# Moving the bias load from the GpSimd DMA queue to the sync DMA queue, and merging the first x load into one call

A Trainium2 kernel in raw Bass, reviewed for correctness before it was run.

## The reference

~~~python
import numpy as np
import jax
import jax.numpy as jnp
def _softmax(x, axis=-1):
    return jax.nn.softmax(x, axis=axis)
def _gelu(x):
    return jax.nn.gelu(x, approximate=True)
def _silu(x):
    return jax.nn.silu(x)
def _sigmoid(x):
    return jax.nn.sigmoid(x)
def _layernorm(x, axis=-1, eps=1e-05):
    m = jnp.mean(x, axis=axis, keepdims=True)
    v = jnp.var(x, axis=axis, keepdims=True)
    return (x - m) / jnp.sqrt(v + eps)
def _scatter_add(tgt, idx, src, axis=0):
    return tgt.at[idx].add(src)
def _segment_sum(src, seg, n):
    return jax.ops.segment_sum(src, seg, n)
kernel_name = 'mk_rec_standalone_d1_rec_r8_546657'
def setup_inputs(seed: int=0):
    np.random.seed(seed)
    _w = jnp.asarray
    def _rec_inputs():
        import jax
        import jax.numpy as jnp
        _rk = jax.random.key(seed)
        r_x = jax.random.randint(jax.random.fold_in(_rk, 1), (512, 6250), 0, 2, jnp.int32)
        return r_x
    r_x = _rec_inputs()
    def _L0_rec_setup():
        import jax, jax.numpy as jnp
        import numpy as np
        B, VOCAB, F = (512, 6250, 64)
        key = jax.random.key(seed)
        k1, k2 = jax.random.split(key, 2)
        x = jax.random.randint(k1, (B, VOCAB), 0, 2, dtype=jnp.int32)
        V = jax.random.normal(k2, (VOCAB, F), dtype=jnp.float32) * 0.05
        bias = jnp.zeros((VOCAB, 1), dtype=jnp.float32)
        g_bias = jnp.zeros((), dtype=jnp.float32)
        return {'x': x, 'V': V, 'bias': bias, 'g_bias': g_bias}
    _L0_rec_all = _L0_rec_setup()
    _L0_rec_in = {k: v for k, v in _L0_rec_all.items() if k in ('V', 'bias', 'g_bias')}
    del _L0_rec_all
    return {'r_x': r_x, 'L0_rec_V': _L0_rec_in['V'], 'L0_rec_bias': _L0_rec_in['bias'], 'L0_rec_g_bias': _L0_rec_in['g_bias']}
def reference(r_x, L0_rec_V, L0_rec_bias, L0_rec_g_bias):
    import jax
    import jax.numpy as jnp
    def _L0_rec_ref(x, V, bias, g_bias):
        import jax, jax.numpy as jnp
        import numpy as np
        B, VOCAB, F = (512, 6250, 64)
        xf = x.astype(V.dtype)
        xv = xf @ V
        sum_sq = jnp.sum(xv * xv, axis=-1)
        sq_sum = xf @ jnp.sum(V * V, axis=-1)
        second_order = 0.5 * (sum_sq - sq_sum)
        linear = g_bias + xf @ bias
        return linear + second_order[:, None]
    y = _L0_rec_ref(r_x, L0_rec_V, L0_rec_bias, L0_rec_g_bias)
    return y
_drawn_inputs = setup_inputs
def setup_inputs(seed=0):
    import zlib
    import numpy as np
    out = dict(_drawn_inputs(seed))
    spreads = {'L0_rec_bias': (0.0, 0.1)}
    factors = {}
    for name, (base, spread) in spreads.items():
        noise = np.random.default_rng([zlib.crc32(name.encode()), seed]).standard_normal(out[name].shape)
        drawn = base * np.exp(spread * noise) if base else spread * noise
        out[name] = jnp.asarray(drawn.astype(out[name].dtype))
    for name, factor in factors.items():
        out[name] = (out[name] * factor).astype(out[name].dtype)
    return out
~~~

## The kernel before

This version passed the check below.

~~~python
import concourse.bass as bass
from concourse import mybir
from contextlib import ExitStack
def factorization_machine(nc, x, V, bias, g_bias, out):
    fp32 = mybir.dt.float32
    bf16 = mybir.dt.bfloat16
    fp8 = mybir.dt.float8e4
    i32 = mybir.dt.int32
    u32 = mybir.dt.uint32
    ALU = mybir.AluOpType
    ACT = mybir.ActivationFunctionType
    AX = mybir.AxisListType
    B, K = x.shape
    F = V.shape[1]
    P = 128
    S = 32
    QUAD = 4
    W = QUAD * S
    NQ = P // S
    T = B // P
    GT = P // S
    G = B // S
    NC = -(-K // P)
    ND = NC // QUAD
    Q = NC * S
    QW = Q // QUAD
    OVER = NQ * Q - K
    START = [i * Q for i in range(NQ - 1)] + [K - Q]
    assert NC == QUAD * ND + 1 and OVER < S and T == QUAD
    E = F + 1
    PARTS = 3
    STRIDE = F + 2
    TOP_BITS = 0xC0C0C0C0
    PAIR = 2
    J = PAIR * QUAD
    W2 = PAIR * W
    NS = ND // PAIR
    HALF = ND // 2
    PIECES = [(t, 0, ND) for t in range(T - 2)] + [(T - 2, 0, HALF), (T - 2, HALF, ND), (T - 1, 0, 6), (T - 1, 6, 10), (T - 1, 10, ND)]
    FIRST_PIECE = list(range(T - 1)) + [T]
    TURNS = []
    for k, (t, d0, d1) in enumerate(PIECES):
        cuts = [0, 1, 3] if (t, d0) == (T - 1, 0) else list(range(d0 // PAIR, d1 // PAIR, 3)) + [d1 // PAIR]
        for s, end in zip(cuts, cuts[1:]):
            TURNS += [(k, t, s, end, [h]) for h in range(PAIR)]
    LAST_TURN = [max(u for u, turn in enumerate(TURNS) if turn[1] == t) for t in range(T)]
    ODD_BEHIND = LAST_TURN[:T - 1] + [LAST_TURN[T - 2] + 4]
    V_LOADS = [(0, 4), (4, 8), (8, 12)]
    CHECKS = [(t, 0, ND, [t]) for t in range(T - 2)] + [(T - 2, 0, HALF, [T - 2]), (T - 2, HALF, ND, [T - 1]), (T - 1, 0, 6, [T]), (T - 1, 10, ND, [T + 2])]
    CHECKED = sum(W * (d1 - d0) + (S if d0 == 0 else 0) for _, d0, d1, _ in CHECKS)
    NP = ND // 2
    NL = len(V_LOADS)
    def chunks(d0, d1):
        return QUAD * d0, QUAD * d1 + (d1 == ND)
    ctx = ExitStack()
    with ctx:
        def sb(name, shape, dt):
            return ctx.enter_context(nc.sbuf_tensor(name, shape, dt))
        def ps(name, shape):
            return ctx.enter_context(nc.psum_tensor(name, shape, fp32))
        def sem(name):
            return ctx.enter_context(nc.semaphore(name))
        x_all = sb("x_all", [P, G * Q], i32)
        x_words = x_all[:, 0:G * QW].bitcast(u32).rearrange("p (t g w) -> p t g w", t=T, g=GT)
        x_turned = x_all[:, G * QW:G * QW + T * ND * P].bitcast(u32).rearrange("p (t d b) -> p t d b", t=T, d=ND)
        x_in = x_all[:, :].rearrange("p (g l) -> p g l", g=G)
        odd_cast = sb("odd_cast", [P, T, GT, S], bf16)
        odd_turned = sb("odd_turned", [P, T, GT, S], bf16)
        v_in = sb("v_in", [P, NC, F], fp32)
        v_rest = sb("v_rest", [P, NC, F], fp32)
        v_sq = sb("v_sq", [P, NC, F], fp32)
        wall = sb("wall", [P, NC, PARTS, STRIDE], bf16)
        bias_in = sb("bias_in", [P, W2], fp32)
        bias_turned = sb("bias_turned", [P, J, S], fp32)
        bias_odd = sb("bias_odd", [P, S], fp32)
        w_sum = sb("w_sum", [P, NC], fp32)
        w_all = sb("w_all", [P, NC], fp32)
        w_rest = sb("w_rest", [P, NC], fp32)
        ones = sb("ones", [P, P], fp32)
        g_in = sb("g_in", [1, PARTS, E], fp32)
        table_in = sb("table_in", [P, 1], fp32)
        xv = sb("xv", [P, T, E], fp32)
        xv_sq = sb("xv_sq", [P, F], fp32)
        y_sb = sb("y_sb", [P, T], fp32)
        seen = sb("seen", [P, GT * S * PAIR], u32)
        seen_any = sb("seen_any", [P, 1], fp32)
        minus_half = sb("minus_half", [P, 1], fp32)
        from_half = sb("from_half", [P, len(CHECKS)], fp32)
        general = sb("general", [1, 1], i32)
        scratch = v_sq[:, :, :].rearrange("p n f -> p (n f)")
        gen_float = scratch[:, 0:B].rearrange("p (g c) -> p g c", g=G)
        gen_turned = scratch[:, B:2 * B]
        gen_weights = scratch[:, 2 * B:2 * B + E]
        gen_sum = scratch[:, 3 * B:3 * B + T * E]
        squares = scratch.bitcast(bf16).rearrange("p (g l) -> p g l", g=GT)
        xv_ps = [ps(f"xv_ps{t}", [P, PARTS, E]) for t in range(T)]
        foreign_ps = ps("foreign_ps", [1, 1])
        gen_ps = ps("gen_ps", [P, T * E])
        g_ps = ps("g_ps", [P, 1])
        x_landed = [sem(f"x_landed{k}") for k in range(len(PIECES))]
        v_landed = [sem(f"v_landed{n}") for n in range(NL)]
        odd_landed = sem("odd_landed")
        bias_landed = sem("bias_landed")
        g_landed = sem("g_landed")
        bias_cleared = sem("bias_cleared")
        overlap_cleared = sem("overlap_cleared")
        bias_cut = sem("bias_cut")
        g_cleared = sem("g_cleared")
        consts_set = sem("consts_set")
        table_loaded = sem("table_loaded")
        bias_turned_ready = sem("bias_turned_ready")
        high_placed = sem("high_placed")
        rest_ready = sem("rest_ready")
        mid_placed = sem("mid_placed")
        low_placed = sem("low_placed")
        v_squared = sem("v_squared")
        v_summed = sem("v_summed")
        w_ready = sem("w_ready")
        w_rest_ready = sem("w_rest_ready")
        w_placed = sem("w_placed")
        odd_cast_ready = sem("odd_cast_ready")
        odd_turned_ready = sem("odd_turned_ready")
        x_turned_ready = sem("x_turned_ready")
        x_seen = sem("x_seen")
        masked = sem("masked")
        multiplied = sem("multiplied")
        xv_ready = sem("xv_ready")
        y_ready = sem("y_ready")
        seen_ready = sem("seen_ready")
        half_squared = sem("half_squared")
        foreign_summed = sem("foreign_summed")
        general_ready = sem("general_ready")
        out_done = sem("out_done")
        gen_x_landed = sem("gen_x_landed")
        gen_float_ready = sem("gen_float_ready")
        gen_turned_ready = sem("gen_turned_ready")
        gen_weights_ready = sem("gen_weights_ready")
        gen_multiplied = sem("gen_multiplied")
        gen_added = sem("gen_added")
        g_spread = sem("g_spread")
        g_added = sem("g_added")
        V_COUNT = 16 * NQ
        def load_v(queue, n, quarters):
            d0, d1 = V_LOADS[n]
            for i in quarters:
                queue.dma_start(
                    v_in[S * i:S * i + S, QUAD * d0:QUAD * d1, :].rearrange("c (s j) f -> c s (j f)", j=J),
                    V[START[i] + S + d0 * W:START[i] + S + d1 * W, :].rearrange("(s c j) f -> c s (j f)", c=S, j=J)
                ).then_inc(v_landed[n], 16)
        def load_odd(queue):
            for i in range(NQ):
                queue.dma_start(v_in[S * i:S * i + S, NC - 1, :], V[START[i]:START[i] + S, :]).then_inc(odd_landed, 16)
        def load_bias(queue):
            queue.dma_start(bias_in[0:1, W2 - S:W2], bias[0:S, :].rearrange("l o -> o l")).then_inc(bias_landed, 16)
            queue.dma_start(bias_in[1:1 + NS, :], bias[S:Q, :].rearrange("(s l) o -> s (l o)", l=W2)
                            ).then_inc(bias_landed, 16)
            for i in range(1, NQ):
                queue.dma_start(bias_in[S * i:S * i + 1 + NS, :],
                                bias[START[i] + S - W2:START[i] + Q, :].rearrange("(s l) o -> s (l o)", l=W2)
                                ).then_inc(bias_landed, 16)
        def load_x(queue, k, quarters=range(NQ)):
            t, d0, d1 = PIECES[k]
            lo, hi = (S + d0 * W if d0 else 0), S + d1 * W
            rows = x.rearrange("(g r m) l -> m r g l", r=S, m=T)[t]
            for i in quarters:
                queue.dma_start(x_words[S * i:S * i + S, t, :, lo // QUAD:hi // QUAD].bitcast(fp8),
                                rows[:, :, START[i] + lo:START[i] + hi]).then_inc(x_landed[k], 16)
        def gen_steps(loop, step):
            with loop(0, NS) as s:
                for j in range(J):
                    step(s * J + j, x_in[:, :, bass.ds(s * W2 + S, W2)].rearrange("p g (c j) -> p j g c", j=J)[:, j],
                         s * J + j)
            step(NC - 1, x_in[:, :, 0:S], NC - 1)
        def halves(words):
            return words.bitcast(bf16).rearrange("p (e h) -> p h e", h=2)[:, 1]
        def v_part(tile, n):
            a, b = chunks(2 * n, 2 * n + 2)
            return tile[:, a:b, :]
        def upper(tile, n):
            a, b = chunks(2 * n, 2 * n + 2)
            return tile[:, a:b, :].bitcast(bf16).rearrange("p n (f h) -> p h n f", h=2)[:, 1]
        def placed(n, part):
            a, b = chunks(2 * n, 2 * n + 2)
            return wall[:, a:b, part, 0:F]
        block = ctx.enter_context(nc.Block())
        @block.sync
        def _(sp):
            for n in range(NL):
                load_v(sp, n, (0, 1))
            load_odd(sp)
            sp.wait_ge(g_cleared, 1)
            sp.dma_start(g_in[:, 0, F:E], g_bias.rearrange("(a b) -> a b", b=1)).then_inc(g_landed, 16)
            y_out = out.rearrange("(p m) o -> p (m o)", m=T)
            sp.wait_ge(y_ready, T)
            sp.dma_start(y_out, y_sb[:, :]).then_inc(out_done, 16)
            sp.wait_ge(general_ready, 1)
            with sp.If(sp.value_load(general[0:1, 0:1], min_val=0, max_val=1) > 0):
                for m in range(T):
                    rows = x.rearrange("(g r m) l -> m r g l", r=S, m=T)[m]
                    for i in range(NQ):
                        sp.dma_start(x_in[S * i:S * i + S, GT * m:GT * m + GT, :],
                                     rows[:, :, START[i]:START[i] + Q]).then_inc(gen_x_landed, 16)
                sp.wait_ge(y_ready, 2 * T)
                sp.dma_start(y_out, y_sb[:, :]).then_inc(out_done, 16)
                sp.wait_ge(out_done, 32)
            sp.wait_ge(out_done, 16)
        @block.gpsimd
        def _(pool):
            def place_low(n):
                pool.wait_ge(rest_ready, n + 1)
                nc.gpsimd.tensor_tensor(placed(n, 2), v_part(v_rest, n), upper(v_rest, n), ALU.subtract
                                        ).then_inc(low_placed, 1)
            def cast_odd(t):
                pool.wait_ge(x_landed[FIRST_PIECE[t]], 16 * NQ)
                nc.gpsimd.tensor_copy(odd_cast[:, t, :, :], x_words[:, t, :, 0:S // QUAD].bitcast(fp8)).then_inc(odd_cast_ready, 1)
            load_x(pool, 0, (0,))
            pool.wait_ge(bias_cleared, 1)
            load_bias(pool)
            load_x(pool, 0, (1, 2, 3))
            place_low(0)
            place_low(1)
            load_x(pool, 1)
            place_low(2)
            place_low(3)
            load_x(pool, 2)
            place_low(4)
            place_low(5)
            cast_odd(0)
            load_x(pool, 3)
            cast_odd(1)
            load_x(pool, 4)
            load_x(pool, 5)
            load_x(pool, 6)
            cast_odd(2)
            cast_odd(3)
        @block.scalar
        def _(act):
            for n in range(NL):
                load_v(act, n, (2, 3))
            act.wait_ge(consts_set, 2)
            nc.scalar.activation(table_in[:, :], ones[:, 0:1], ACT.Square).then_inc(table_loaded, 1)
            def square_and_place_high(n):
                act.wait_ge(v_landed[n // 2], V_COUNT)
                if n == NP - 1:
                    act.wait_ge(overlap_cleared, 1)
                nc.scalar.activation(v_part(v_sq, n), v_part(v_in, n), ACT.Square).then_inc(v_squared, 1)
                nc.scalar.copy(placed(n, 0), upper(v_in, n)).then_inc(high_placed, 1)
            def place_mid(n):
                act.wait_ge(rest_ready, n + 1)
                nc.scalar.copy(placed(n, 1), upper(v_rest, n)).then_inc(mid_placed, 1)
            def place_w(n):
                a, b = chunks(*V_LOADS[n])
                act.wait_ge(w_ready, n + 1 + (n == NL - 1))
                nc.scalar.copy(wall[:, a:b, 0, F], halves(w_all[:, a:b])).then_inc(w_placed, 1)
                act.wait_ge(w_rest_ready, n + 1)
                nc.scalar.copy(wall[:, a:b, 1, F], halves(w_rest[:, a:b])).then_inc(w_placed, 1)
            def check(n):
                t, d0, d1, pieces = CHECKS[n]
                lo, hi = (S + d0 * W if d0 else 0), S + d1 * W
                for k in pieces:
                    act.wait_ge(x_landed[k], 16 * NQ)
                if n:
                    act.wait_ge(half_squared, n)
                nc.scalar.activation(squares[:, :, lo:hi], x_words[:, t, :, lo // QUAD:hi // QUAD].bitcast(fp8), ACT.Square,
                                     bias=minus_half[:, 0:1], accum_out=from_half[:, n:n + 1]).then_inc(half_squared, 1)
            for n in range(NL):
                square_and_place_high(2 * n)
                square_and_place_high(2 * n + 1)
                place_mid(2 * n)
                place_mid(2 * n + 1)
                if n == 1:
                    place_w(0)
                if n:
                    place_w(n)
            act.wait_ge(v_summed, NP)
            for n in range(len(CHECKS)):
                check(n)
            act.wait_ge(general_ready, 1)
            with act.If(act.value_load(general[0:1, 0:1], min_val=0, max_val=1) > 0):
                def step(n, entries, chunk):
                    act.wait_ge(gen_turned_ready, n + 1)
                    nc.scalar.copy(gen_float, entries).then_inc(gen_float_ready, 1)
                act.wait_ge(gen_x_landed, 16 * NQ * T)
                gen_steps(act.Fori, step)
        @block.vector
        def _(dve):
            nc.vector.memset(bias_in[:, :], 0.0).then_inc(bias_cleared, 1)
            nc.vector.memset(ones[:, :], 1.0).then_inc(consts_set, 1)
            nc.vector.memset(minus_half[:, :], -0.5).then_inc(consts_set, 1)
            nc.vector.memset(g_in[:, :, :], 0.0).then_inc(g_cleared, 1)
            def keep_rest(n):
                dve.wait_ge(v_landed[n // 2], V_COUNT)
                if n == NP - 1:
                    dve.wait_ge(overlap_cleared, 1)
                nc.vector.tensor_tensor(v_part(v_rest, n), v_part(v_in, n), upper(v_in, n), ALU.subtract
                                        ).then_inc(rest_ready, 1)
            def sum_squares(n):
                a, b = chunks(2 * n, 2 * n + 2)
                dve.wait_ge(v_squared, n + 1)
                nc.vector.tensor_reduce(w_sum[:, a:b], v_sq[:, a:b, :], AX.X, ALU.add).then_inc(v_summed, 1)
            def weigh(n):
                d0, d1 = V_LOADS[n]
                a, b = chunks(d0, d1)
                if n == 0:
                    dve.wait_ge(bias_turned_ready, 2)
                quads = slice(QUAD * d0, QUAD * d1)
                dve.wait_ge(v_summed, 2 * n + 2)
                if n == NL - 1:
                    nc.vector.scalar_tensor_tensor(w_all[:, NC - 1:NC], w_sum[:, NC - 1:NC], -0.5, bias_odd[:, 0:1],
                                                   ALU.mult, ALU.add).then_inc(w_ready, 1)
                nc.vector.scalar_tensor_tensor(w_all[:, quads].rearrange("p (s j) -> p s j", j=J),
                                               w_sum[:, quads].rearrange("p (s j) -> p s j", j=J), -0.5,
                                               bias_turned[:, :, 1 + d0 // PAIR:1 + d1 // PAIR].rearrange("p j s -> p s j"),
                                               ALU.mult, ALU.add).then_inc(w_ready, 1)
                dve.wait_ge(w_ready, n + 1 + (n == NL - 1))
                nc.vector.tensor_tensor(w_rest[:, a:b], w_all[:, a:b], halves(w_all[:, a:b]), ALU.subtract
                                        ).then_inc(w_rest_ready, 1)
                dve.wait_ge(w_rest_ready, n + 1)
                nc.vector.tensor_tensor(wall[:, a:b, 2, F], w_rest[:, a:b], halves(w_rest[:, a:b]), ALU.subtract
                                        ).then_inc(w_placed, 1)
            def part_words(t, s0, s1):
                return x_words[:, t, :, (S + s0 * W2) // QUAD:(S + s1 * W2) // QUAD]
            def turn(u):
                k, t, s0, s1, words = TURNS[u]
                dve.wait_ge(x_landed[k], 16 * NQ)
                turned = x_turned[:, t, PAIR * s0:PAIR * s1, :].rearrange("p (s d) (g r) -> p d s g r", d=PAIR, r=S)
                entries = part_words(t, s0, s1).rearrange("p g (s c d) -> p d s g c", c=S, d=PAIR)
                nc.vector.transpose(turned[:, words[0]], entries[:, words[0]]).then_inc(x_turned_ready, 1)
            def turn_odd(t):
                dve.wait_ge(odd_cast_ready, t + 1)
                nc.vector.transpose(odd_turned[:, t, :, :], odd_cast[:, t, :, :]).then_inc(odd_turned_ready, 1)
            def combine(t):
                dve.wait_ge(multiplied, t + 1)
                nc.vector.tensor_reduce(xv[:, t, :], xv_ps[t][:, :, :].rearrange("p k e -> p e k"), AX.X, ALU.add
                                        ).then_inc(xv_ready, 1)
                dve.wait_ge(xv_ready, t + 1)
                if t:
                    dve.wait_ge(y_ready, t)
                nc.vector.tensor_tensor_reduce(xv_sq[:, :], xv[:, t, 0:F], xv[:, t, 0:F], 0.5, xv[:, t, F:E],
                                               ALU.mult, ALU.add, y_sb[:, t:t + 1]).then_inc(y_ready, 1)
            last_quarter = S * (NQ - 1)
            keep_rest(0)
            keep_rest(1)
            sum_squares(0)
            sum_squares(1)
            keep_rest(2)
            keep_rest(3)
            sum_squares(2)
            sum_squares(3)
            dve.wait_ge(bias_landed, 16 * (NQ + 1))
            nc.vector.memset(bias_in[last_quarter:last_quarter + 1, W2 - S:W2 - S + OVER], 0.0
                             ).then_inc(bias_cut, 1)
            dve.wait_ge(bias_cut, 1)
            nc.vector.transpose(bias_odd[:, :], bias_in[:, W2 - S:W2]).then_inc(bias_turned_ready, 1)
            nc.vector.transpose(bias_turned[:, :, :], bias_in[:, :].rearrange("p (c j) -> p j c", j=J)
                                ).then_inc(bias_turned_ready, 1)
            weigh(0)
            weigh(1)
            dve.wait_ge(odd_landed, 16 * NQ)
            nc.vector.memset(v_in[last_quarter:last_quarter + OVER, NC - 1, :], 0.0).then_inc(overlap_cleared, 1)
            keep_rest(4)
            keep_rest(5)
            sum_squares(4)
            sum_squares(5)
            weigh(2)
            for t in range(T - 1):
                first = 4 * t
                turn(first)
                turn(first + 1)
                turn(first + 2)
                turn(first + 3)
                turn_odd(t)
                if t:
                    combine(t - 1)
            first = 4 * (T - 1)
            for u in range(first, first + 4):
                turn(u)
            turn_odd(T - 1)
            combine(T - 2)
            turn(first + 4)
            turn(first + 5)
            groups = seen[:, :].rearrange("p (g c) -> p g c", g=GT)
            nc.vector.tensor_tensor(groups, part_words(T - 1, 3, 4), part_words(T - 1, 4, 5), ALU.bitwise_or).then_inc(x_seen, 1)
            turn(first + 6)
            turn(first + 7)
            dve.wait_ge(x_seen, 1)
            nc.vector.tensor_scalar(seen[:, :], seen[:, :], TOP_BITS, None, ALU.bitwise_and).then_inc(masked, 1)
            dve.wait_ge(masked, 1)
            nc.vector.tensor_reduce(seen_any[:, :], seen[:, :], AX.X, ALU.max).then_inc(seen_ready, 1)
            combine(T - 1)
            dve.wait_ge(foreign_summed, 1)
            nc.vector.tensor_scalar(general[0:1, 0:1], foreign_ps[0:1, 0:1], 0.25 * P * GT * CHECKED, None, ALU.not_equal
                                    ).then_inc(general_ready, 1)
            dve.wait_ge(general_ready, 1)
            with dve.If(dve.value_load(general[0:1, 0:1], min_val=0, max_val=1) > 0):
                dve.sem_inc(gen_turned_ready, 1)
                nc.vector.memset(gen_sum, 0.0).then_inc(gen_added, 1)
                dve.wait_ge(gen_added, 1)
                def step(n, entries, chunk):
                    dve.wait_ge(gen_float_ready, n + 1)
                    nc.vector.transpose(gen_turned.rearrange("p (g r) -> p g r", g=G),
                                        gen_float).then_inc(gen_turned_ready, 1)
                    nc.vector.tensor_copy(gen_weights[:, 0:F], v_in[:, bass.ds(chunk, 1), :].rearrange("p n f -> p (n f)")
                                          ).then_inc(gen_weights_ready, 1)
                    nc.vector.tensor_copy(gen_weights[:, F:E], w_all[:, bass.ds(chunk, 1)]).then_inc(gen_weights_ready, 1)
                    dve.wait_ge(gen_multiplied, n + 1)
                    nc.vector.tensor_tensor(gen_sum, gen_sum, gen_ps[:, :], ALU.add).then_inc(gen_added, 1)
                    dve.wait_ge(gen_added, n + 2)
                gen_steps(dve.Fori, step)
                dve.wait_ge(g_spread, 1)
                dve.wait_ge(out_done, 16)
                sums = gen_sum.rearrange("p (t e) -> p t e", t=T)
                nc.vector.tensor_scalar(sums[:, :, F], sums[:, :, F], g_ps[:, 0:1], None, ALU.add).then_inc(g_added, 1)
                dve.wait_ge(g_added, 1)
                for t in range(T):
                    dve.wait_ge(y_ready, T + t)
                    nc.vector.tensor_tensor_reduce(xv_sq[:, :], sums[:, t, 0:F], sums[:, t, 0:F], 0.5, sums[:, t, F:E],
                                                   ALU.mult, ALU.add, y_sb[:, t:t + 1]).then_inc(y_ready, 1)
        @block.tensor
        def _(pe):
            pe.wait_ge(consts_set, 2)
            pe.wait_ge(g_landed, 16)
            nc.tensor.matmul(g_ps[:, 0:1], ones[0:1, :], g_in[0:1, 0, F:E], start=True, stop=True).then_inc(g_spread, 1)
            for t in range(T):
                nc.tensor.matmul(xv_ps[t][:, :, :], ones[0:1, :], g_in[0:1, :, :], start=True, stop=False)
            for u, (k, t, s0, s1, words) in enumerate(TURNS):
                if t == 0:
                    pe.wait_ge(high_placed, s1)
                    pe.wait_ge(mid_placed, s1)
                    pe.wait_ge(low_placed, s1)
                    pe.wait_ge(w_placed, PARTS * -(-s1 // 2))
                pe.wait_ge(x_turned_ready, u + 1)
                for d in [PAIR * s + word for s in range(s0, s1) for word in words]:
                    rows = x_turned[:, t, d, :].bitcast(fp8).rearrange("p (b q) -> p q b", q=QUAD)
                    for q in range(QUAD):
                        last = nc.tensor.matmul(xv_ps[t][:, :, :], rows[:, q, :], wall[:, QUAD * d + q, :, 0:E],
                                                start=False, stop=(u == LAST_TURN[T - 1] and d == ND - 1 and q == QUAD - 1))
                if u == ODD_BEHIND[t]:
                    pe.wait_ge(odd_turned_ready, t + 1)
                    last = nc.tensor.matmul(xv_ps[t][:, :, :], odd_turned[:, t, :, :].rearrange("p g r -> p (g r)"),
                                     wall[:, NC - 1, :, 0:E], start=False, stop=(t < T - 1))
                if u == LAST_TURN[t]:
                    last.then_inc(multiplied, 1)
            pe.wait_ge(seen_ready, 1)
            nc.tensor.matmul(foreign_ps[0:1, 0:1], seen_any[:, :], ones[:, 0:1], start=True, stop=False)
            for n in range(len(CHECKS)):
                pe.wait_ge(half_squared, n + 1)
                last = nc.tensor.matmul(foreign_ps[0:1, 0:1], from_half[:, n:n + 1], ones[:, 0:1], start=False,
                                        stop=(n == len(CHECKS) - 1))
            last.then_inc(foreign_summed, 1)
            pe.wait_ge(general_ready, 1)
            with pe.If(pe.value_load(general[0:1, 0:1], min_val=0, max_val=1) > 0):
                def step(n, entries, chunk):
                    pe.wait_ge(gen_turned_ready, n + 2)
                    pe.wait_ge(gen_weights_ready, n * 2 + 2)
                    pe.wait_ge(gen_added, n + 1)
                    for t in range(T):
                        last = nc.tensor.matmul(gen_ps[:, t * E:t * E + E], gen_turned[:, t * P:t * P + P], gen_weights,
                                                start=True, stop=True)
                    last.then_inc(gen_multiplied, 1)
                with pe.Fori(0, NC) as n:
                    step(n, None, None)
_INS = ['r_x', 'L0_rec_V', 'L0_rec_bias', 'L0_rec_g_bias']
_OUTS = [((512, 1), 'float32')]
def kernel(**inputs):
    import numpy as _np
    import concourse.bacc as _bacc
    from concourse import mybir as _mybir
    from concourse.bass_utils import run_bass_kernel_spmd as _run
    nc = _bacc.Bacc("TRN2", target_bir_lowering=False, num_devices=1)
    arrays, args = {}, []
    for name in _INS:
        a = _np.ascontiguousarray(inputs[name])
        arrays[f"in_{name}_dram"] = a
        args.append(nc.dram_tensor(f"in_{name}_dram", a.shape, _mybir.dt.from_np(a.dtype), kind="ExternalInput").ap())
    for i, (shape, dtype) in enumerate(_OUTS):
        dt = _mybir.dt.from_np(_np.dtype(dtype))
        args.append(nc.dram_tensor(f"out_{i}_dram", shape, dt, kind="ExternalOutput").ap())
    factorization_machine(nc, *args)
    r = _run(nc, [arrays], core_ids=[0])
    got = tuple(r.results[0][f"out_{i}_dram"] for i in range(len(_OUTS)))
    return got[0]
~~~

## The change

The bias vector does not need the GpSimd queue, because its transfers change no dtype. Issuing them from the sync queue after the first V loads leaves GpSimd free to send the four quarters of the first casting x load back to back. The wait for the cleared bias buffer moves along with the loads. Counts, layouts and arithmetic are meant to stay as they were.

~~~diff
--- before.py
+++ after.py
@@ -186,8 +186,10 @@
         @block.sync
         def _(sp):
             for n in range(NL):
                 load_v(sp, n, (0, 1))
+            sp.wait_ge(bias_cleared, 1)
+            load_bias(sp)
             load_odd(sp)
             sp.wait_ge(g_cleared, 1)
             sp.dma_start(g_in[:, 0, F:E], g_bias.rearrange("(a b) -> a b", b=1)).then_inc(g_landed, 16)
             y_out = out.rearrange("(p m) o -> p (m o)", m=T)
@@ -212,12 +214,9 @@
                                         ).then_inc(low_placed, 1)
             def cast_odd(t):
                 pool.wait_ge(x_landed[FIRST_PIECE[t]], 16 * NQ)
                 nc.gpsimd.tensor_copy(odd_cast[:, t, :, :], x_words[:, t, :, 0:S // QUAD].bitcast(fp8)).then_inc(odd_cast_ready, 1)
-            load_x(pool, 0, (0,))
-            pool.wait_ge(bias_cleared, 1)
-            load_bias(pool)
-            load_x(pool, 0, (1, 2, 3))
+            load_x(pool, 0)
             place_low(0)
             place_low(1)
             load_x(pool, 1)
             place_low(2)
~~~

## The check

The check is the build for the chip, then a run in the instruction-level simulator with its race detector on. The run must end, and the outputs must be finite and agree with the reference within bounds. The ways it can end:

A. it passes
B. a data race: two accesses to the same memory (SBUF, PSUM or DRAM) that nothing orders, a PSUM bank conflict among them
C. a semaphore race: a wait that different increments can meet, or an increment or clear that is not ordered with a wait and can change what the wait sees
D. deadlock or hang: instructions wait on each other for ever, whether the build finds the cycle, the simulator stops, or the run times out
E. NaN or inf turns up in an output or on the way
F. wrong values: finite, but they differ from the reference by more than the check allows
G. a read of memory that was never written or still holds another tile's data, or an access out of bounds
H. the build refuses the kernel: no space, an operand or instruction that the hardware rules do not allow, or a check of the builder such as low-precision accumulation
I. the chip stops the program with an error

## The review, before the run

Constants for the given shapes: K=6250, NC=49, ND=12, Q=1568, OVER=22, START=[0, 1568, 3136, 4682], W2=256, NS=6, NQ=4.

**bias_in, write after write.** The vector engine clears the whole buffer with `nc.vector.memset(bias_in[:, :], 0.0).then_inc(bias_cleared, 1)`. The five DMAs then write parts of it. The queue that issues them now executes `sp.wait_ge(bias_cleared, 1)` directly before `load_bias(sp)`, so the order still exists. No other engine waits on `bias_cleared`, and it has a single increment.

**bias_in, read after write.** Each of the five DMAs adds 16 to `bias_landed`, a total of 80. The vector engine waits for `16 * (NQ + 1)` = 80. Only the full count satisfies it, so partial counts from several transfers in flight cannot pass the wait early. The later memset at partition 96 sits behind this wait, and both transposes sit behind this wait and `bias_cut`.

**Destinations and bounds.** The DMAs write row 0 columns 224–255, rows 1–6, 32–38, 64–70 and 96–102, which are disjoint. Sources are bias[0:32], bias[32:1568] (6·256 elements), and START[i]-224 to START[i]+1568 (7·256 elements). The lowest of the last three starts at 1344 and the highest ends at 6250, so all are in range. Rows that no DMA writes keep the memset zeros, so the transposes read no unwritten bytes.

**Legality on the sync queue.** Source and destination are both fp32. The Trainium skill, "DMA: Bandwidth & Descriptors", ties casting transfers to GpSimd; the x loads into fp8 stay there, and the bias loads cast nothing. The last dimension is contiguous on both sides, including `rearrange("l o -> o l")` on a [32, 1] slice. Descriptor counts are tiny. A one-partition transfer already runs on this queue for `g_in`.

**x_landed[0].** It was fed by quarter (0,) and then (1,2,3). `load_x(pool, 0)` now uses the default `range(NQ)`, so four DMAs still give 64, matching `16 * NQ`. The x loads never touched `bias_in`, so dropping the wait from GpSimd removes no needed order. No earlier write of `x_all` exists for them to wait on.

**Deadlock.** The new sync wait depends on the first vector instruction, which waits for nothing. The six V loads are issued before it. `load_odd` and the `g_in` load now follow the bias DMAs in issue order, but issuing waits on nothing else except `g_cleared` before the `g_in` load, which comes from a vector memset that waits for nothing. Tensor's `pe.wait_ge(g_landed, 16)` and the vector engine's `dve.wait_ge(odd_landed, 16 * NQ)` are only delayed. The scalar chain from `place_w(0)` to `weigh(0)` to `bias_turned_ready` needs `bias_landed`, which depends only on sync and that memset. GpSimd's `place_low` waits on `rest_ready`, and `keep_rest(0)` to `keep_rest(3)` precede the bias wait on the vector engine. There is no cycle.

**Other semaphores.** `odd_landed` still receives 64, `g_landed` 16 and each `v_landed[n]` 64, two quarters from sync and two from scalar. `out_done` waits are untouched.

**PSUM and numerics.** No matmul, flag, bank or accumulation group changes. The bias values and their layout are identical, so `w_all` and the result are too. The general branch still begins at `general_ready` and reaches `x_all` through unchanged waits.

**Least trusted place.** It is the handover `bias_cleared` → sync → `bias_landed` → vector. Leaving the wait behind on GpSimd would have made a write race on `bias_in`, but the diff moves it with the loads. The second doubt is whether GpSimd's old wait ordered something else by accident. Its later instructions are x DMAs, `place_low` and `cast_odd`; the last two carry waits for their inputs, and their outputs `wall` part 2 and `odd_cast` have no earlier writer on those bytes.

Chances: A 94%, B 2%, C 1%, D 1%, E 0.3%, F 0.5%, G 0.4%, H 0.6%, I 0.2%.

Forecast: A.

## The result

The version passed the check. It also gave the right result on a Trainium2 chip.

## An earlier try

An earlier version of this change failed with a data race:

~~~text
RaceCondition: Single-core race (core 0)
READ(wall) without proper synchronization with prior op WRITE(wall) which is Activation instruction #27, but this READ is only synchronized with Activation instructions through #26.
Prior Instruction I-200 : ACT TensorCopy out=[dt.bfloat16@wall_set+7920:[[9702, 128], [198, 9], [1, 64]]] in=[dt.bfloat16@v_in_set+5121:[[6272, 128], [2, 576]]]  update:S[high_placed]++1
Current Instruction I-805 :  PE Matmult out=[dt.float32@xv_bank_set:R[PE_tmp_677][[2048, 128], [1, 195]]] in=[dt.bfloat16@wall_set+9504:[[9702, 128], [66, 3], [1, 65]], dt.bfloat16@odd_turned_set:R[PE_tmp_803][[512, 128], [1, 128]]] start_tensor_calc=False stop_tensor_calc=False tile_size=(128, 128) tile_position=(0, 0) 
~~~

From that version to this one:

~~~diff
--- before.py
+++ after.py
@@ -31,7 +31,6 @@
     PARTS = 3
     STRIDE = F + 2
     TOP_BITS = 0xC0C0C0C0
-    BANK = 512
     PAIR = 2
     J = PAIR * QUAD
     W2 = PAIR * W
@@ -44,16 +43,13 @@
         cuts = [0, 1, 3] if (t, d0) == (T - 1, 0) else list(range(d0 // PAIR, d1 // PAIR, 3)) + [d1 // PAIR]
         for s, end in zip(cuts, cuts[1:]):
             TURNS += [(k, t, s, end, [h]) for h in range(PAIR)]
-    STEPS = [(s, end, h) for _, t, s, end, (h,) in TURNS if t == T - 1]
-    FREED = [1 if t == T - 1 else 1 + 2 * h for _, t, _, _, (h,) in TURNS]
-    assert sum(FREED) == T * len(STEPS)
-    ODD_BEHIND = 4
+    LAST_TURN = [max(u for u, turn in enumerate(TURNS) if turn[1] == t) for t in range(T)]
+    ODD_BEHIND = LAST_TURN[:T - 1] + [LAST_TURN[T - 2] + 4]
     V_LOADS = [(0, 4), (4, 8), (8, 12)]
     CHECKS = [(t, 0, ND, [t]) for t in range(T - 2)] + [(T - 2, 0, HALF, [T - 2]), (T - 2, HALF, ND, [T - 1]), (T - 1, 0, 6, [T]), (T - 1, 10, ND, [T + 2])]
     CHECKED = sum(W * (d1 - d0) + (S if d0 == 0 else 0) for _, d0, d1, _ in CHECKS)
     NP = ND // 2
     NL = len(V_LOADS)
-    WEIGHT_WAITS = {0: (NP // 2, 2 * PARTS), ODD_BEHIND: (NP, 3 * PARTS)}
     def chunks(d0, d1):
         return QUAD * d0, QUAD * d1 + (d1 == ND)
     ctx = ExitStack()
@@ -97,8 +93,7 @@
         gen_weights = scratch[:, 2 * B:2 * B + E]
         gen_sum = scratch[:, 3 * B:3 * B + T * E]
         squares = scratch.bitcast(bf16).rearrange("p (g l) -> p g l", g=GT)
-        xv_bank = ps("xv_bank", [P, T, BANK])
-        xv_ps = [xv_bank[:, t, 0:PARTS * E].rearrange("p (k e) -> p k e", e=E) for t in range(T)]
+        xv_ps = [ps(f"xv_ps{t}", [P, PARTS, E]) for t in range(T)]
         foreign_ps = ps("foreign_ps", [1, 1])
         gen_ps = ps("gen_ps", [P, T * E])
         g_ps = ps("g_ps", [P, 1])
@@ -192,6 +187,8 @@
         def _(sp):
             for n in range(NL):
                 load_v(sp, n, (0, 1))
+            sp.wait_ge(bias_cleared, 1)
+            load_bias(sp)
             load_odd(sp)
             sp.wait_ge(g_cleared, 1)
             sp.dma_start(g_in[:, 0, F:E], g_bias.rearrange("(a b) -> a b", b=1)).then_inc(g_landed, 16)
@@ -218,10 +215,7 @@
             def cast_odd(t):
                 pool.wait_ge(x_landed[FIRST_PIECE[t]], 16 * NQ)
                 nc.gpsimd.tensor_copy(odd_cast[:, t, :, :], x_words[:, t, :, 0:S // QUAD].bitcast(fp8)).then_inc(odd_cast_ready, 1)
-            load_x(pool, 0, (0,))
-            pool.wait_ge(bias_cleared, 1)
-            load_bias(pool)
-            load_x(pool, 0, (1, 2, 3))
+            load_x(pool, 0)
             place_low(0)
             place_low(1)
             load_x(pool, 1)
@@ -330,7 +324,7 @@
                 dve.wait_ge(x_landed[k], 16 * NQ)
                 turned = x_turned[:, t, PAIR * s0:PAIR * s1, :].rearrange("p (s d) (g r) -> p d s g r", d=PAIR, r=S)
                 entries = part_words(t, s0, s1).rearrange("p g (s c d) -> p d s g c", c=S, d=PAIR)
-                nc.vector.transpose(turned[:, words[0]], entries[:, words[0]]).then_inc(x_turned_ready, FREED[u])
+                nc.vector.transpose(turned[:, words[0]], entries[:, words[0]]).then_inc(x_turned_ready, 1)
             def turn_odd(t):
                 dve.wait_ge(odd_cast_ready, t + 1)
                 nc.vector.transpose(odd_turned[:, t, :, :], odd_cast[:, t, :, :]).then_inc(odd_turned_ready, 1)
@@ -372,9 +366,9 @@
                 first = 4 * t
                 turn(first)
                 turn(first + 1)
-                turn_odd(t)
                 turn(first + 2)
                 turn(first + 3)
+                turn_odd(t)
                 if t:
                     combine(t - 1)
             first = 4 * (T - 1)
@@ -425,28 +419,27 @@
         def _(pe):
             pe.wait_ge(consts_set, 2)
             pe.wait_ge(g_landed, 16)
-            with pe.Fori(0, T) as t:
-                turned = x_turned[:, bass.ds(t, 1), :, :].rearrange("p t d b -> p (t d) b")
-                odd = odd_turned[:, bass.ds(t, 1), :, :].rearrange("p t g r -> p (t g r)")
-                sums = xv_bank[:, bass.ds(t, 1), 0:PARTS * E].rearrange("p t e -> p (t e)")
-                nc.tensor.matmul(sums, ones[0:1, :], g_in[0:1, :, :].rearrange("p k e -> p (k e)"), start=True, stop=False)
-                for n, (s0, s1, word) in enumerate(STEPS):
-                    if n in WEIGHT_WAITS:
-                        placed_parts, placed_w = WEIGHT_WAITS[n]
-                        pe.wait_ge(high_placed, placed_parts)
-                        pe.wait_ge(mid_placed, placed_parts)
-                        pe.wait_ge(low_placed, placed_parts)
-                        pe.wait_ge(w_placed, placed_w)
-                    pe.wait_ge(x_turned_ready, t * len(STEPS) + (n + 1))
-                    for d in [PAIR * s + word for s in range(s0, s1)]:
-                        rows = turned[:, d, :].bitcast(fp8).rearrange("p (b q) -> p q b", q=QUAD)
-                        for q in range(QUAD):
-                            last = nc.tensor.matmul(sums, rows[:, q, :], wall[:, QUAD * d + q, :, 0:E], start=False,
-                                                    stop=(d == ND - 1 and q == QUAD - 1))
-                    if n == ODD_BEHIND - 1:
-                        pe.wait_ge(odd_turned_ready, t + 1)
-                        nc.tensor.matmul(sums, odd, wall[:, NC - 1, :, 0:E], start=False, stop=False)
-                last.then_inc(multiplied, 1)
+            nc.tensor.matmul(g_ps[:, 0:1], ones[0:1, :], g_in[0:1, 0, F:E], start=True, stop=True).then_inc(g_spread, 1)
+            for t in range(T):
+                nc.tensor.matmul(xv_ps[t][:, :, :], ones[0:1, :], g_in[0:1, :, :], start=True, stop=False)
+            for u, (k, t, s0, s1, words) in enumerate(TURNS):
+                if t == 0:
+                    pe.wait_ge(high_placed, s1)
+                    pe.wait_ge(mid_placed, s1)
+                    pe.wait_ge(low_placed, s1)
+                    pe.wait_ge(w_placed, PARTS * -(-s1 // 2))
+                pe.wait_ge(x_turned_ready, u + 1)
+                for d in [PAIR * s + word for s in range(s0, s1) for word in words]:
+                    rows = x_turned[:, t, d, :].bitcast(fp8).rearrange("p (b q) -> p q b", q=QUAD)
+                    for q in range(QUAD):
+                        last = nc.tensor.matmul(xv_ps[t][:, :, :], rows[:, q, :], wall[:, QUAD * d + q, :, 0:E],
+                                                start=False, stop=(u == LAST_TURN[T - 1] and d == ND - 1 and q == QUAD - 1))
+                if u == ODD_BEHIND[t]:
+                    pe.wait_ge(odd_turned_ready, t + 1)
+                    last = nc.tensor.matmul(xv_ps[t][:, :, :], odd_turned[:, t, :, :].rearrange("p g r -> p (g r)"),
+                                     wall[:, NC - 1, :, 0:E], start=False, stop=(t < T - 1))
+                if u == LAST_TURN[t]:
+                    last.then_inc(multiplied, 1)
             pe.wait_ge(seen_ready, 1)
             nc.tensor.matmul(foreign_ps[0:1, 0:1], seen_any[:, :], ones[:, 0:1], start=True, stop=False)
             for n in range(len(CHECKS)):
@@ -456,7 +449,6 @@
             last.then_inc(foreign_summed, 1)
             pe.wait_ge(general_ready, 1)
             with pe.If(pe.value_load(general[0:1, 0:1], min_val=0, max_val=1) > 0):
-                nc.tensor.matmul(g_ps[:, 0:1], ones[0:1, :], g_in[0:1, 0, F:E], start=True, stop=True).then_inc(g_spread, 1)
                 def step(n, entries, chunk):
                     pe.wait_ge(gen_turned_ready, n + 2)
                     pe.wait_ge(gen_weights_ready, n * 2 + 2)
~~~

## Which parts matter

Each of these was run through the same check:

- the change without its part at lines 190 to 190 (from `load_odd(sp)`) of the kernel before: deadlocked ("DeadlockException: Deadlock detected! / simulate(): machine quiescent with 17 timeline(s) still parked — deadlock: /   core 0 I-123: parked on SemWait { wait: SyncWait { sync_type: semaphore, id: 121, ant_name: Some("rest_ready"), wait_mode: sem_ge_imm, wait_value: Some(5), wait_reg: None }, receive_overhead_ns: 35 }")
- the change without its part at lines 216 to 219 (from `load_x(pool, 0, (0,))`) of the kernel before: failed with a data race ("RaceCondition: Single-core race (core 0) / WRITE(bias_in) without proper synchronization with prior op WRITE(bias_in) that updates bias_landed to 16, but this WRITE only waited on bias_landed >= 0. Both are SDMA packets (numbered per (queue, engine) ring, over the whole run, in the order their producers registered them): prior is packets on SWDGE queue 0 (qPoolDynamic) engines 0,1,2,3,4,5,6,7,8,9,10,11,12,13,14,15 (#1 on engine 0); current is packets on HWDGE queue of SP (qSPDynamicHW) engines 0 (#6 on engine 0): different DMA queues, and nothing but a w")

## Why

The change moves five bias DMAs from GpSimd's queue to the sync queue. It holds because the order and the count moved with them.

**Clear before load.** The vector engine runs `nc.vector.memset(bias_in[:, :], 0.0).then_inc(bias_cleared, 1)`. Sync now runs `sp.wait_ge(bias_cleared, 1)` directly before `load_bias(sp)`. Dropping only that wait would leave the memset and the DMA writes of the same bytes unordered; this was not run.

**One issuer only.** The run that kept the old GpSimd lines beside the new sync lines failed with a race: "WRITE(bias_in) without proper synchronization with prior op WRITE(bias_in) that updates bias_landed to 16, but this WRITE only waited on bias_landed >= 0". The prior packets were on the GpSimd queue and the current one on sync's queue. Both copies would write the same values to the same bytes. Both queues waited for the memset, but that does not order the two loads against each other. So deleting `load_bias(pool)` is part of correctness.

**Load before use.** `load_bias` issues 1 + 1 + 3 DMAs of 16 each, which makes 80. The vector engine waits for `16 * (NQ + 1)` = 80 before it touches `bias_in` again. The five share one semaphore, and only the full total shows that all have landed. The destinations are disjoint: row 0, rows 1–6, 32–38, 64–70 and 96–102. Rows that no DMA reaches hold the memset zeros.

**No missing load and no cycle.** The run without the sync part had no bias load at all and deadlocked, with a wait for `rest_ready` at 5.
- On the vector engine, `dve.wait_ge(bias_landed, 16 * (NQ + 1))` stands after `keep_rest(3)` and before `keep_rest(4)`.
- With no load that wait never ends, so `rest_ready` stops at 4.
- ScalarE comes to `place_w(0)` before `place_mid(4)` and stops there on `w_ready`, because `weigh(0)` is also behind the bias wait. The waiter for 5 is therefore `place_low(4)` on GpSimd.

In the passing version the only semaphore wait on sync before the bias load is for the first vector memset, which waits for nothing. The loads are therefore issued and the chain moves.

**x_landed[0].** The old calls for quarter (0,) and quarters (1, 2, 3) gave 16 + 48. `load_x(pool, 0)` gives 64 through its default `range(NQ)`, which matches `16 * NQ`. The x loads never touch `bias_in`, so they lose no needed order.

**The earlier try.** It did not yet carry the bias move: the diff from it to this version adds `load_bias(sp)` and removes `load_bias(pool)`. It had a different tensor-engine loop, and the race it reported lies in that loop. The read starts at wall+9504 = 48·198, which is chunk `NC - 1`. The write covers nine chunks from 7920/198 = 40, so it is the last `high_placed` copy.
- There the odd-chunk matmul ran at `n == ODD_BEHIND - 1`, step 3, and in the first pass of the loop the tensor engine had by then waited for `high_placed` only up to `NP // 2` = 3. The wait for `NP` stood at step 4.
- Here `ODD_BEHIND[0]` is `LAST_TURN[0]` = 3, and turn 2 has already waited for `high_placed` at `s1` = 6.

The passing version has the tensor-engine loop of the kernel before, so that race says nothing about the bias move.

**Not settled.** The merge of the x calls was not run apart from the removal of the GpSimd bias load. No timing is shown, so nothing says whether the kernel became faster.

## On a chip

The version also gave the right result on a Trainium2 chip, so the simulator's verdict does not stand alone; how many runs that was is not shown. The Trainium skill, "DMA: Bandwidth & Descriptors", says that on HWDGE part of a DMA's 16 can be posted before any data lands, so on silicon safety rests on the code's wait for the full 80.

## The review in hindsight

The forecast was right. The deciding step was the handover `bias_cleared` → sync → `bias_landed` → vector, together with the count of five DMAs against the wait for 80. Both runs with a part left out failed around that handover: one wrote `bias_in` from two queues, the other never filled `bias_landed`.

There is one small gap. The deadlock paragraph says "`keep_rest(0)` to `keep_rest(3)` precede the bias wait on the vector engine" and stops there. `place_low(4)` and `place_low(5)` need `keep_rest(4)` and `keep_rest(5)`, which stand after that wait, so GpSimd does depend on the bias load. The conclusion survives because sync's load waits for nothing from GpSimd; the paragraph does say that `bias_landed` "depends only on sync and that memset", but GpSimd's dependence on it was not written down. The wait for `rest_ready` at 5, which the message of the run without the sync part prints, is part of that dependence.

The remark that "Leaving the wait behind on GpSimd would have made a write race" is sound reasoning that was not run. The run shown left the whole load behind, not only the wait.

## What to carry to other kernels

When a DMA moves to another engine's queue, check three things: its wait moves with it, the old issue is deleted, and the semaphore total still equals the consumer's wait. Two queues that write the same bytes race even when both waited for the same clear, as the run with both loads showed. Then follow the consumer's wait to everything behind it in that engine's program, since other engines may depend on those later instructions. When one try bundles several edits, match the offsets in the race report to an instruction before blaming any one of them.
